# A change to a kernel

A Trainium2 kernel in raw Bass. Each change is traced through the code before it is run; then its result is given, and at the end why.

## The inputs

From the reference program:

~~~python
kernel_name = 'mk_adj_ffn_d2_adj_r2_054f98'
~~~

The reference program's inputs, by name, type and shape:

~~~text
x: float32 [64, 128, 128]
adj: int32 [64, 128, 128]
L0_gnn_W: float32 [128, 128]
L0_gnn_a: float32 [256]
L0_ffn_router_w1: float32 [128, 64]
L0_ffn_router_b1: float32 [64]
L0_ffn_router_w2: float32 [64, 6]
L0_ffn_router_b2: float32 [6]
L0_ffn_expert_w1: float32 [6, 128, 128]
L0_ffn_expert_b1: float32 [6, 128]
L0_ffn_expert_w2: float32 [6, 128, 128]
L0_ffn_expert_b2: float32 [6, 128]
L0_ffn_expert_w3: float32 [6, 128, 128]
L0_ffn_expert_b3: float32 [6, 128]
L1_gnn_W: float32 [128, 128]
L1_gnn_a: float32 [256, 1]
L1_ffn_Wr: float32 [128, 8]
L1_ffn_br: float32 [8]
L1_ffn_W1: float32 [8, 128, 256]
L1_ffn_b1: float32 [8, 256]
L1_ffn_W2: float32 [8, 256, 128]
L1_ffn_b2: float32 [8, 128]
L1_ffn_gamma: float32 [128]
L1_ffn_beta: float32 [128]
~~~

## The kernel

This version passes the check below. Parts that the changes do not touch are left out, as marked.

~~~python
import concourse.bass as bass
from concourse import mybir
F32 = mybir.dt.float32
F32R = mybir.dt.float32r
BF16 = mybir.dt.bfloat16
I32 = mybir.dt.int32
U32 = mybir.dt.uint32
ALU = mybir.AluOpType
ACT = mybir.ActivationFunctionType
AX = mybir.AxisListType.X
P = 128
NG = 64
GG = 4
N = NG // GG
GW = GG * P
E0 = 6
RH = 64
# ... lines 18 to 33 left out
LEAD = {"norm0": 3, "attn0": 2, "route": 1, "experts": 0, "attn1": -1, "pool": -2}
# ... lines 35 to 45 left out
def norm_stage(nc, name):
# ... lines 47 to 59 left out
    st["xn_ready"] = nc.alloc_semaphore(name + "_xn_ready")
# ... lines 61 to 71 left out
def norm_root(st, p, eps, minus_half, g, rstd_used):
    p.wait_ge(st["var_ready"], g + 1)
    p.tensor_tensor(st["vare"][:, :], st["mv"][:, :, 1], eps[:, :], ALU.add).then_inc(st["vare_ready"], 1)
    p.wait_ge(st["vare_ready"], g + 1)
    need(p, rstd_used, g)
    p.tensor_tensor(st["rstd"][:, :], st["vare"][:, :], minus_half[:, :], ALU.pow).then_inc(st["rstd_ready"], 1)
# ... lines 78 to 83 left out
def norm_apply_act(st, a, dst, src, g):
    a.wait_ge(st["shift_step"], 2 * g + 2)
    for t in range(GG):
        last = a.activation(dst(t), src(t), ACT.Identity, bias=st["shift"][:, t:t + 1],
                            scale=st["rstd"][:, t:t + 1])
    last.then_inc(st["xn_ready"], 1)
def norm_apply(st, v, dst, src, g):
# ... lines 91 to 94 left out
    last.then_inc(st["xn_ready"], 1)
def attn_stage(nc, name, bank, parts):
# ... lines 97 to 99 left out
    def sem(what):
        return nc.alloc_semaphore(name + "_" + what)
# ... lines 102 to 140 left out
    st["x_ready"] = sem("x_ready")
# ... lines 142 to 186 left out
def attn_act_rows(st, a, g):
    a.wait_ge(st["rows_done"], g + 1)
    need(a, st["z_done"], g)
    a.activation(st["rows"][:, :], st["bank"].bitcast(BF16)[:, 0:P], ACT.Copy).then_inc(st["rows_ready"], 1)
def attn_act_z(st, a, g):
    a.wait_ge(st["z_done"], g + 1)
    need(a, st["x_ready"], g)
    a.activation(st["lk"][:, :], st["bank"][:, :], ACT.Copy).then_inc(st["z_ready"], 1)
def attn_act_exp(st, a, g):
# ... lines 196 to 198 left out
    for t in range(GG):
        s = slice(t * P, (t + 1) * P)
        last = a.activation(st["pr"][:, s], st["lk"][:, s], ACT.Exp, bias=st["nm"][:, t:t + 1])
    last.then_inc(st["pr_ready"], 1)
def attn_act_prT(st, a, g):
    a.wait_ge(st["prT_done"], g + 1)
    need(a, st["x_ready"], g)
    a.activation(st["prT"][:, :], st["bank"][:, :], ACT.Copy).then_inc(st["prT_ready"], 1)
def attn_act_elu(st, a, g):
# ... lines 208 to 210 left out
    a.activation(st["lk"][:, :], st["lk"][:, :], ACT.Relu, bias=1.0, scale=-1.0).then_inc(st["yneg_ready"], 1)
# ... lines 212 to 237 left out
def attn_dve_negative(st, v, x, const_ready, g):
# ... lines 239 to 241 left out
    v.tensor_tensor(x[:, cols(g)], st["prT"][:, :], st["lk"][:, :], ALU.subtract).then_inc(st["x_ready"], 1)
# ... lines 243 to 252 left out
def attn_pool_negative(st, p, x, const_ready, g):
# ... lines 254 to 257 left out
    p.tensor_tensor(x[:, cols(g)], st["prT"][:, :], st["lk"][:, :], ALU.subtract).then_inc(st["x_ready"], 1)
def build(nc, A, out):
    def sb(name, shape, dt=F32):
        return nc.alloc_sbuf_tensor(name, shape, dt)
    def sem(name):
        return nc.alloc_semaphore(name)
    bank = [nc.alloc_psum_tensor("bank%d" % b, [P, GW], F32)[:, :] for b in range(4)]
    wide = nc.alloc_psum_tensor("wide", [P, 4 * GW], F32)
    bank += [wide[:, b * GW:(b + 1) * GW] for b in range(4)]
    b_h2, b_h1, b_out, b_pool, b_at0, b_parts, b_at1, b_misc = bank
# ... lines 268 to 272 left out
    late_z = [b_h2[:, lane[0]], b_out[:, lane[1]]]
    late_parts = [b_at0[:, 0:2 * STRIDE].rearrange("p (t c) -> p t c", t=2),
                  b_misc[:, 0:2 * STRIDE].rearrange("p (t c) -> p t c", t=2)]
# ... lines 276 to 285 left out
    minus_half = sb("minus_half", [P, GG])
    minus_one = sb("minus_one", [P, GG])
    eps = sb("eps", [P, GG])
# ... lines 289 to 292 left out
    at0 = attn_stage(nc, "at0", b_at0, at0_parts)
    at1 = attn_stage(nc, "at1", b_at1, at1_parts)
    rn = norm_stage(nc, "route")
# ... lines 296 to 298 left out
    xnTh = sb("xnTh", [P, 2, GW], F32R)
    xnTl = sb("xnTl", [P, 2, GW], F32R)
    rw1h = sb("rw1h", [P, RH], F32R)
    rw1l = sb("rw1l", [P, RH], F32R)
    rb1 = sb("rb1", [RH, 1])
    rh = sb("rh", [RH + 1, GW])
    rw2 = sb("rw2", [RH + 1, E0])
# ... lines 306 to 309 left out
    w2 = sb("w2", [P, E0, P])
    w3 = sb("w3", [P, E0, P])
    b1 = sb("b1", [P, E0])
    b2 = sb("b2", [P, E0])
# ... lines 314 to 361 left out
    hid = [at0["lk"], at0["pr"], p_xn, w2[:, 0:GG, :].rearrange("p a d -> p (a d)")]
# ... lines 363 to 371 left out
    small_loaded = sem("small_loaded")
# ... lines 373 to 389 left out
    xnTh_ready = sem("xnTh_ready")
    xnTl_ready = sem("xnTl_ready")
    rh_done = sem("rh_done")
    rh_ready = sem("rh_ready")
# ... lines 394 to 440 left out
    def rounds(eng, body, end=N - 4):
        for i in range(-3, 3):
            body(i, i)
        with eng.Fori(3, end, 2) as i:
            body(i, 3)
            body(i + 1, 4)
        for i in range(end + 1, N + 2):
            body(i, i)
    def chosen(engine, first, count):
        return nc.values_load_multi_w_load_instructions(
            gidx[0:1, bass.ds(first * 2, 2 * count)], engines=(engine,), min_val=0, max_val=E1 - 1,
            skip_runtime_bounds_check_because="clamped to these bounds where gidx is written")[1]
    def live(stage, i0, shift=0):
        return 0 <= i0 + LEAD[stage] + shift < N
    def last(i0):
        return i0 == N - 1 - LEAD["pool"]
    def newest(i, i0, stage):
        lead = LEAD[stage] + 1
# ... lines 459 to 461 left out
    with nc.Block() as block:
        @block.sync
        def _(sp):
            xg = A["x"].rearrange("(g t) p d -> g p t d", t=GG)
            ag = A["adj"].rearrange("(g t) p d -> g p t d", t=GG)
            def load_late():
                w2d = A["L1_ffn_W2"].rearrange("e (c f) d -> f e c d", c=FC)
                for c in range(FC):
                    sp.dma_start(W2[:, :, c * P:(c + 1) * P], w2d[:, :, c, :]).then_inc(late_loaded, 16)
                with nc.allow_non_contiguous_dma(reason="bias columns, once"):
                    for c in range(FC):
                        sp.dma_start(b1col[:, c, :], A["L1_ffn_b1"][:, c * P:(c + 1) * P].rearrange("e p -> p e"))\
                            .then_inc(late_loaded, 16)
                sp.dma_start(b2e[:, :], A["L1_ffn_b2"]).then_inc(late_loaded, 16)
                sp.dma_start(wr[:, :], A["L1_ffn_Wr"]).then_inc(late_loaded, 16)
                sp.dma_start(br[:, :], A["L1_ffn_br"].partition_broadcast(NG)).then_inc(late_loaded, 16)
                sp.dma_start(gamma[:, :], A["L1_ffn_gamma"].partition_broadcast(P)).then_inc(late_loaded, 16)
                sp.dma_start(beta[:, :], A["L1_ffn_beta"].partition_broadcast(P)).then_inc(late_loaded, 16)
# ... lines 480 to 495 left out
            sp.dma_start(at0["w"][:, 0:P], A["L0_gnn_W"]).then_inc(early_loaded, 16)
            sp.dma_start(at1["w"][:, 0:P], A["L1_gnn_W"]).then_inc(early_loaded, 16)
            def weights(g, par, ahead):
                settle(sp, const_ready)
                sp.wait_ge(wrow_ready, g + 1)
                sp.dma_start(w_dram[par].rearrange("e (t p) -> (e t) p", p=P), wrow[0:KW, :]).then_inc(w_stored, 16)
                settle(sp, const_ready)
                sp.wait_ge(w_stored, 16 * g + 16)
                for e in range(E0):
                    if e == 4:
                        ahead()
                    settle(sp, const_ready)
                    need(sp, h2w_ready, (g - 1) * E0 + e + 1)
                    sp.dma_start(wide_w[:, e, :], w_dram[par, e].partition_broadcast(P)).then_inc(w_loaded[e], 16)
            load(0, -1)
            load(1, 1)
            sp.wait_ge(b3_zero, 1)
# ... lines 513 to 518 stand in the diff
                    if i0 >= 1 - LEAD["norm0"] and live("norm0", i0, 1):
                        load(i + 4, i0 % 2)
                if live("route", i0):
                    weights(i + 1, (i0 + 1) % 2, ahead)
                else:
                    ahead()
            rounds(sp, body, N - 6)
            sp.wait_ge(h2w_ready, N * E0)
            sp.dma_start(w1r, A["L1_ffn_W1"].rearrange("e d f -> d e f")).then_inc(w1_resident, 16)
            def load_w1(g, par, first=0, count=GG):
                picked = chosen(mybir.EngineType.SP, GG * g + first, count)
                for t in range(first, first + count):
                    slot = GG * par + t
                    need(sp, up_done, GG * g + t + 1 - SLOT)
                    for k in range(2):
                        sp.dma_start(w1c[:, slot, k, :], A["L1_ffn_W1"][bass.ds(picked[2 * (t - first) + k], 1)]
# ... lines 535 to 555 left out
        def _(p):
# ... lines 557 to 566 left out
            p.memset(minus_half[:, :], -0.5).then_inc(const_ready, 1)
            p.memset(eps[:, :], EPS).then_inc(const_ready, 1)
# ... lines 569 to 578 left out
                p.affine_select(out=spread[:, :, :, :].rearrange("p w t d -> p (w t) d"),
                                in_=spread[:, :, :, :].rearrange("p w t d -> p (w t) d"),
                                compare_op=ALU.not_equal, fill=1.0, base=-q,
                                pattern=[[-16, 2 * GG], [0, P]], channel_multiplier=1).then_inc(spread_step, 1)
            def later_constants():
                p.memset(level[:, :, :], JUST_BELOW).then_inc(const_step, 1)
                p.memset(tilemark[:, :, :], 0.0).then_inc(const_step, 1)
                p.memset(wgt[:, :, :], 0.0).then_inc(const_step, 1)
                p.wait_ge(const_step, 6)
                p.affine_select(out=level[:, :, :], in_=level[:, :, :], compare_op=ALU.is_gt, fill=0.0, base=0,
                                pattern=[[1, E0], [-1, E0]], channel_multiplier=0).then_inc(level_ready, 1)
                p.affine_select(out=tilemark[:, :, :], in_=tilemark[:, :, :], compare_op=ALU.not_equal, fill=1.0,
                                base=0, pattern=[[-1, GG], [-GG, P // GG]], channel_multiplier=1)\
                    .then_inc(const_step, 1)
            def expert_numbers():
# ... lines 594 to 603 stand in the diff
                    attn_pool_split(at0, p, zero, N)
                if live("attn1", i0, -1) and not last(i0):
                    attn_pool_negative(at1, p, x, const_ready, i - 2)
                if live("attn1", i0) and i0 != N:
                    attn_pool_split(at1, p, zero, i - 1)
                if last(i0):
                    norm_root(rn, p, eps, minus_half, N, rn["xn_ready"])
                    p.wait_ge(rn["rstd_ready"], N + 1)
                    p.tensor_tensor(rn["shift0"][:, :], rn["mv"][:, :, 0], rn["rstd"][:, :], ALU.mult)\
                        .then_inc(rn["shift_step"], 1)
                    p.wait_ge(rn["shift_step"], 1)
                    p.tensor_tensor(rn["shift"][:, :], rn["shift0"][:, :], minus_one[:, :], ALU.mult)\
                        .then_inc(rn["shift_step"], 1)
                    p.tensor_copy(rstd3[:, (N - 1) * GG:N * GG], rn["rstd"][:, :])
                elif live("pool", i0):
                    g = i - 2
                    norm_root(pn, p, eps, minus_half, g, pn["xn_ready"])
                    norm_shift(pn, p, minus_one, g)
                    p.tensor_copy(rstd3[:, bass.ds(g * GG, GG)], pn["rstd"][:, :])
                if live("norm0", i0):
                    norm_root(at0["norm"], p, eps, minus_half, i + 3, at0["wh_ready"])
                if live("route", i0, 1) and i0 != -LEAD["route"]:
                    norm_root(rn, p, eps, minus_half, i + 2, rn["xn_ready"])
                if i0 == -LEAD["norm0"]:
                    later_constants()
                if i0 == 1 - LEAD["norm0"]:
# ... lines 630 to 633 left out
            def group(g, g0, par):
                if g0 > 1:
                    finish(g - 2, par)
                if g0 > 0:
                    norm_root(fn, p, eps, minus_half, g - 1, fn["xn_ready"])
# ... lines 639 to 642 left out
            def finish(g, par):
                p.wait_ge(fn["xn_ready"], g + 1)
# ... lines 645 to 649 left out
            with p.Fori(4, N - 1, 2) as g:
                group(g, 4, 0)
                group(g + 1, 5, 1)
            finish(N - 2, 0)
            norm_root(fn, p, eps, minus_half, N - 1, fn["xn_ready"])
        @block.scalar
        def _(a):
            with nc.allow_non_contiguous_dma(reason="bias columns, once"):
                a.dma_start(at0["a"][:, :], A["L0_gnn_a"].rearrange("(t p) -> p t", p=P)).then_inc(early_loaded, 16)
                a.dma_start(at1["a"][:, :], A["L1_gnn_a"].rearrange("(t p) a -> p (t a)", p=P))\
                    .then_inc(early_loaded, 16)
                a.dma_start(rb1[:, :], A["L0_ffn_router_b1"].unsqueeze(1)).then_inc(small_loaded, 16)
                a.dma_start(rw2[0:RH, :], A["L0_ffn_router_w2"]).then_inc(small_loaded, 16)
                a.dma_start(rw2[RH:RH + 1, :], A["L0_ffn_router_b2"].unsqueeze(0)).then_inc(small_loaded, 16)
                a.dma_start(b1[:, :], A["L0_ffn_expert_b1"].rearrange("e p -> p e")).then_inc(small_loaded, 16)
# ... lines 665 to 675 stand in the diff
                a.wait_ge(l2_done, n + 1)
                need(a, h2w_ready, n - 1)
                a.activation(h2[:, e % 2, :], b_h2[:, :], ACT.Relu, bias=b2[:, e:e + 1]).then_inc(h2_ready, 1)
            def relu1(n, e):
                a.wait_ge(l1_done, n + 1)
                a.activation(h1[:, e % 2, :], b_h1[:, :], ACT.Relu, bias=b1[:, e:e + 1]).then_inc(h1_ready, 1)
            def x_tile(g):
                return lambda t: x[:, bass.ds(g * GW + t * P, P)]
            def buf_tile(buf):
                return lambda t: buf[:, t * P:(t + 1) * P]
            def pooled(g):
                a.wait_ge(p_xnT_done, g + 1)
                for t in range(GG):
                    m = bass.ds(g * GG + t, 1)
                    last = a.activation(xnT3[:, bass.ds(g * GW + t * P, P)], b_pool[:, t * P:(t + 1) * P],
                                        ACT.Copy, accum_out=msum[:, m])
                last.then_inc(xnT3_ready, 1)
            def late_attention():
# ... lines 694 to 698 left out
                a.activation(at0["rows"][:, :], b_out.bitcast(BF16)[:, 0:P], ACT.Copy).then_inc(at0["rows_ready"], 1)
                for q in range(2):
                    a.wait_ge(at0["z_done"], N + 1 + q)
                    need(a, at0["x_ready"], N)
                    a.activation(at0["lk"][:, lane[q]], late_z[q], ACT.Copy).then_inc(at0["z_ready"], 1)
                for q in range(2):
                    a.wait_ge(at0["lk_ready"], N + 1 + q)
                    a.wait_ge(at0["nm_ready"], N + 1 + q)
                    for t in range(2 * q, 2 * q + 2):
                        c = slice(t * P, (t + 1) * P)
                        last_t = a.activation(at0["pr"][:, c], at0["lk"][:, c], ACT.Exp, bias=at0["nm"][:, t:t + 1])
# ... lines 710 to 713 left out
                for q in range(2):
# ... lines 715 to 717 left out
                    a.activation(at0["lk"][:, lane[q]], at0["lk"][:, lane[q]], ACT.Relu, bias=1.0, scale=-1.0)\
                        .then_inc(at0["yneg_ready"], 1)
            def body(i, i0):
                if i0 == N:
                    late_attention()
                if i0 >= N:
                    return
                run = live("experts", i0)
                if i0 == -LEAD["route"]:
                    a.wait_ge(small_loaded, SMALL)
                    a.wait_ge(split_step, 5)
                attn0, attn1, route, pool = (live(k, i0) for k in ("attn0", "attn1", "route", "pool"))
                n = i * E0
                if run and i0 > 0:
                    relu2(n, 0)
                if live("attn1", i0, -1):
# ... lines 734 to 773 stand in the diff
                    a.wait_ge(route_step, ROUTE * (i + 1) + 2)
                    a.activation(pe0[:, :, :], lgd[:, :, :], ACT.Exp).then_inc(pe0_ready, 1)
                if i0 == -LEAD["route"]:
                    route_exp()
# ... lines 778 to 784 stand in the diff
                    route_exp()
                if attn1:
                    attn_act_rows(at1, a, i - 1)
                if route:
                    a.wait_ge(route_step, ROUTE * (i + 1) + 5)
                    a.activation(pq[:, :, :], pd[:, :, :], ACT.Exp).then_inc(pq_ready, 1)
                if pool:
                    need(a, p_xnT_done, i - 2)
                    norm_apply_act(pn, a, buf_tile(p_xn), x_tile(i - 2), i - 2)
                if run:
                    relu2(n + 4, 4)
# ... lines 796 to 802 stand in the diff
                    relu1(n + 5, 5)
                if attn1:
                    attn_act_z(at1, a, i - 1)
                if pool:
                    pooled(i - 2)
                if live("attn0", i0, 1):
                    attn_act_xT(at0, a, i + 3)
# ... lines 810 to 815 stand in the diff
                if attn1:
                    attn_act_exp(at1, a, i - 1)
                if route:
                    g = i + 1
                    a.wait_ge(wrow_ready, g + 1)
                    need(a, l2_done, (g - 1) * E0 + 3)
                    a.activation(wrows[:, :], wrow[:, :], ACT.Copy).then_inc(wrow_high, 1)
                if i0 == -LEAD["route"]:
                    relu2(1, 1)
            rounds(a, body)
            a.wait_ge(msum_done, 2)
            a.activation(msum[:, NG - 2 * GG:NG], b_pool[:, 0:2 * GG], ACT.Copy).then_inc(msum_ready, 1)
            a.wait_ge(head_dve, 2)
            a.activation(hd[:, 3, :], hd[:, 0, :], ACT.Exp, bias=hd[:, 2, 0:1]).then_inc(head_act, 1)
# ... lines 830 to 839 left out
            def gelus(m, t, experts):
                a.wait_ge(up_done, m + 1)
                need(a, down_done, m - 3)
                for j in range(2 * FC):
                    k, c = j // FC, j % FC
                    s = slice(j * P, (j + 1) * P)
                    last = a.activation(hid[t][:, s], up_bank[t][:, s], ACT.Gelu,
                                        bias=b1col[:, c, bass.ds(experts[k], 1)])
# ... lines 848 to 854 left out
            def group(g, g0, par):
                picked = chosen(mybir.EngineType.Activation, GG * g, GG)
                if g0 == 0:
# ... lines 858 to 862 left out
                    a.activation(hd[:, 10, 2:4], eps[0:NG, 0:2], ACT.Gelu)
# ... lines 864 to 885 left out
        def _(v):
# ... lines 887 to 895 left out
            def split_w1():
                v.wait_ge(raw_loaded, RAW)
                v.memset(rh[RH:RH + 1, :], 1.0).then_inc(split_step, 1)
                raw = h1[:, :, :].rearrange("p a f -> p (a f)")[:, 0:E0 * P]
                v.tensor_copy(w1h[:, :], raw).then_inc(split_step, 1)
                v.tensor_copy(rw1h[:, :], h2[:, 0, 0:RH]).then_inc(split_step, 1)
                v.wait_ge(split_step, 3)
                v.tensor_tensor(w1l[:, :], raw, w1h[:, :].bitcast(F32), ALU.subtract).then_inc(split_step, 1)
                v.tensor_tensor(rw1l[:, :], h2[:, 0, 0:RH], rw1h[:, :].bitcast(F32), ALU.subtract)\
                    .then_inc(split_step, 1)
            def split_b3():
                v.wait_ge(small_loaded, SMALL)
                v.wait_ge(const_step, 7)
                v.wait_ge(level_ready, 1)
                v.tensor_reduce(rowtile[:, :], tilemark[:, :, :], AX, ALU.max).then_inc(split_step, 1)
                v.tensor_copy(b3h[:, :], b3[:, :]).then_inc(split_step, 1)
# ... lines 912 to 918 stand in the diff
            def x_tile(g):
                return lambda t: x[:, bass.ds(g * GW + t * P, P)]
            def buf_tile(buf):
                return lambda t: buf[:, t * P:(t + 1) * P]
            def make_mask(g, par):
                v.wait_ge(adj_loaded, 16 * g + 16)
                v.tensor_scalar(mask[:, cols(g)], adj_in[:, par, :], 0.0, MASKED, ALU.is_le, ALU.mult)\
                    .then_inc(mask_ready, 1)
            def weigh(n, g, e):
                v.wait_ge(h2_ready, n + 1)
                v.wait_ge(w_loaded[e], 16 * g + 16)
                need(v, l3_done, n - 1)
                v.tensor_tensor(h2w[:, e % 2, :], h2[:, e % 2, :], wide_w[:, e, :], ALU.mult).then_inc(h2w_ready, 1)
            def route_first(g):
                base = ROUTE * g
                v.wait_ge(lg_done, g + 1)
                lg = b_misc[:, 0:GG * E0].rearrange("p (t e) -> p t e", t=GG)
# ... lines 936 to 980 left out
            def weight_rows(g):
# ... lines 982 to 985 left out
                v.tensor_copy(wrow[:, :], b_misc[0:KB, 0:P]).then_inc(wrow_ready, 1)
            def weight_low(g):
                v.wait_ge(wrow_high, g + 1)
                low = slice(32, 32 + KW)
                v.tensor_tensor(wrows[low, :], wrow[low, :], wrows[low, :].bitcast(F32), ALU.subtract)\
                    .then_inc(wrow_low, 1)
            def measure(st, g, source_ready, value, src=None):
                settle(v, const_ready)
                v.wait_ge(source_ready, value)
                need(v, st["var_ready"], g)
                norm_measure(st, v, src or x_tile(g), g, st["xn_ready"] if st in (rn, pn) else st["rstd_ready"])
            def late_attention():
                v.wait_ge(l3_done, N * E0)
                v.wait_ge(at1["x_ready"], N - 2)
                v.tensor_tensor(xe[:, 1 - N % 2, :], b_out[:, :], x[:, cols(N - 1)], ALU.add).then_inc(x_experts_ready, 1)
                measure(at1["norm"], N - 1, x_experts_ready, N, lambda t: xe[:, 1 - N % 2, t * P:(t + 1) * P])
# ... lines 1002 to 1018 left out
                measure(pn, N - 2, at1["x_ready"], N - 1)
# ... lines 1020 to 1031 left out
                for q in range(2):
                    xh = slice((N - 1) * GW + 2 * q * P, (N - 1) * GW + 2 * (q + 1) * P)
                    v.wait_ge(at0["elu_ready"], N + 1 + q)
                    v.wait_ge(at0["yneg_ready"], N + 1 + q)
                    v.tensor_tensor(x[:, xh], at0["prT"][:, lane[q]], at0["lk"][:, lane[q]], ALU.subtract)\
                        .then_inc(at0["x_ready"], 1)
                measure(rn, N, at0["x_ready"], N + 2, x_tile(N - 1))
                v.wait_ge(r_xnT_done, N)
                norm_apply(pn, v, buf_tile(r_xn), x_tile(N - 2), N - 2)
                v.wait_ge(p_xnT_done, N - 2)
                norm_apply(rn, v, buf_tile(p_xn), x_tile(N - 1), N)
            def body(i, i0):
                if i0 == N:
                    late_attention()
                if i0 >= N:
                    return
# ... lines 1048 to 1065 stand in the diff
                    v.wait_ge(l3_done, i * E0)
                    need(v, at1["x_ready"], i - 2)
                    v.tensor_tensor(xe[:, (i0 + 1) % 2, :], b_out[:, :], x[:, cols(i - 1)], ALU.add)\
                        .then_inc(x_experts_ready, 1)
                if live("attn1", i0, -1):
                    attn_dve_y(at1, v, i - 2)
                if attn1:
                    measure(at1["norm"], i - 1, x_experts_ready, i, lambda t: xe[:, (i0 + 1) % 2, t * P:(t + 1) * P])
                def route_low(g, par):
                    v.wait_ge(xnTh_ready, g + 1)
                    v.tensor_tensor(xnTl[:, par, :], b_misc[:, :], xnTh[:, par, :].bitcast(F32),
                                    ALU.subtract).then_inc(xnTl_ready, 1)
                if run and i0 > 0:
                    weigh(n, i, 0)
                if route and i0 != 0:
                    route_low(i + 1, (i0 + 1) % 2)
                if run and i0 > 0:
# ... lines 1083 to 1095 stand in the diff
                if live("norm0", i0) and i0 != -LEAD["route"]:
                    make_mask(i + 3, (i0 + 1) % 2)
                if i0 == -LEAD["attn0"]:
                    split_b3()
                if pool:
# ... lines 1101 to 1113 stand in the diff
                if i0 == -LEAD["route"]:
                    measure(at0["norm"], 2, x_loaded, 16 * 3)
                    make_mask(2, 0)
                if attn0:
                    attn_dve_positive(at0, v, x[:, cols(i + 2)], const_ready, i + 2)
                    attn_dve_negative(at0, v, x, const_ready, i + 2)
                if run:
                    weigh(n + 4, i, 4)
                if attn1:
                    attn_dve_max(at1, v, i - 1)
                if live("route", i0, 1) and i0 != -LEAD["route"]:
                    measure(rn, i + 2, at0["x_ready"], i + 3)
                if route and i0 != -LEAD["route"]:
                    weight_rows(i + 1)
                if run:
                    weigh(n + 5, i, 5)
# ... lines 1130 to 1139 left out
            step(v.scalar_tensor_tensor(h(0), b_misc[0:NG, 0:E1], 1.0 / P, br[:, :], ALU.mult, ALU.add))
# ... lines 1141 to 1148 left out
            step(v.reciprocal(h(5), b_misc[0:NG, 0:E1]))
# ... lines 1150 to 1160 left out
            v.tensor_scalar(gidx[0:1, 0:2 * NG].rearrange("p (m k) -> p k m", k=2),
                            b_misc[0:1, 0:2 * NG].rearrange("p (k m) -> p k m", k=2),
# ... lines 1163 to 1175 left out
            v.tensor_copy(gatesT[:, :], b_misc[0:E1, GW // 2:GW // 2 + NG]).then_inc(bmix_step, 1)
# ... lines 1177 to 1179 left out
            v.tensor_copy(bmix[:, :], b_misc[0:NG, GW // 2 + NG:GW // 2 + NG + P]).then_inc(bmix_step, 1)
            def tail_sum(g, par):
# ... lines 1182 to 1198 left out
                norm_measure(fn, v, buf_tile(sm[par]), g, fn["xn_ready"])
# ... lines 1200 to 1275 left out
        def _(pe):
# ... lines 1277 to 1280 left out
            def busy_fill(i0, count):
                if -LEAD["attn0"] <= i0 < 0:
                    busy(b_pool, count)
# ... lines 1284 to 1297 left out
            def layer1(n, g, par, e):
                ws = slice(e * P, (e + 1) * P)
                pe.matmul(b_h1[:, :], w1h[:, ws], xnTh[:, par, :], start=True, stop=False)
                pe.matmul(b_h1[:, :], w1l[:, ws], xnTh[:, par, :], start=False, stop=False)
                pe.matmul(b_h1[:, :], w1h[:, ws], xnTl[:, par, :], start=False, stop=True)\
                    .then_inc(l1_done, 1)
            def layer2(n, e):
                pe.wait_ge(h1_ready, n + 1)
                need(pe, h2_ready, n)
                pe.matmul(b_h2[:, :], w2[:, e, :], h1[:, e % 2, :], start=True, stop=True).then_inc(l2_done, 1)
            def bias3(g):
                pe.wait_ge(wrow_low, g + 1)
                need(pe, x_experts_ready, g)
                pe.matmul(b_out[:, :], wrows[:, :], b3x[:, :, :].rearrange("p t d -> p (t d)"), start=True, stop=False,
                          skip_group_check=True)
            def layer3(n, e):
                pe.wait_ge(h2w_ready, n + 1)
                for t in range(GG):
                    s = slice(t * P, (t + 1) * P)
                    last = pe.matmul(b_out[:, s], h2w[:, e % 2, s], w3[:, e, :], start=False,
                                     stop=(e == E0 - 1), skip_group_check=True)
                last.then_inc(l3_done, 1)
            def weights_transpose(g):
                pe.wait_ge(route_step, ROUTE * (g + 1))
                pe.transpose(b_misc[0:KB, 0:P], wgt[:, :, :].rearrange("p r c -> p (r c)")[:, 0:KB], ident[:, :])\
                    .then_inc(wrow_done, 1)
            def route_transpose(i, i0):
                pe.wait_ge(rn["xn_ready"], i + 2)
                need(pe, wrow_ready, i + 1)
                for t in range(GG):
# ... lines 1328 to 1339 stand in the diff
                for t in range(GG):
                    last = pe.matmul(b_misc[:, t * E0:(t + 1) * E0], rh[:, t * P:(t + 1) * P], rw2[:, :],
                                     start=True, stop=True)
                last.then_inc(lg_done, 1)
            def pool_transpose(i, i0):
                g = i - 2
                pe.wait_ge(pn["xn_ready"], g + 1)
                need(pe, xnT3_ready, g)
                for t in range(GG):
                    q = slice(t * P, (t + 1) * P)
                    last = pe.transpose(b_pool[:, q], p_xn[:, q], ident[:, :])
                last.then_inc(p_xnT_done, 1)
            def late_attention():
                layer3(N * E0 - 1, E0 - 1)
# ... lines 1354 to 1368 left out
                pe.transpose(b_out.bitcast(BF16)[:, 0:P], at0["src"][:, :], identb[:, :]).then_inc(at0["rows_done"], 1)
# ... lines 1370 to 1399 left out
                pool_sums(rn, N - 1, N + 1, 2, GG)
# ... lines 1401 to 1408 left out
            def body(i, i0):
# ... lines 1410 to 1413 left out
                run = live("experts", i0)
                attn0, attn1, route, pool = (live(k, i0) for k in ("attn0", "attn1", "route", "pool"))
                par = i0 % 2
                n = i * E0
                if i0 == -LEAD["attn0"]:
                    pe.wait_ge(spread_step, 6)
                    pe.wait_ge(ones_ready, 2)
                if i0 == -LEAD["route"]:
                    pe.wait_ge(small_loaded, SMALL)
                    pe.wait_ge(split_step, 5)
                if i0 == 0:
                    pe.wait_ge(split_step, 12)
                if run and i0 > 0:
                    layer2(n, 0)
                if live("attn1", i0, -1):
# ... lines 1429 to 1439 stand in the diff
                if attn0:
# ... lines 1441 to 1497 stand in the diff
                    attn_pe_scores(at1, pe, identb, mask, spread, i - 1)
                if run:
                    layer3(n + 3, 3)
                if pool:
                    pool_transpose(i, i0)
                if i0 == -LEAD["route"]:
                    layer2(0, 0)
                    weights_transpose(0)
                    layer1(1, 0, 1 - par, 1)
                if live("attn0", i0, 1):
                    busy_fill(i0, 5 if i0 < -LEAD["route"] else 0)
                    if i0 == -LEAD["norm0"]:
                        pe.wait_ge(wc_ready, 1)
                        attn_pe_transpose_x(at0, pe, ident, x, 0, x_loaded, 16)
# ... lines 1512 to 1514 left out
                    busy_fill(i0, 3 if i0 < -LEAD["route"] else 0)
                if route and i0 != -LEAD["route"]:
                    weights_transpose(i + 1)
                if run:
                    layer2(n + 5, 5)
                if live("experts", i0, 1) and run:
                    pe.wait_ge(xnTl_ready, i + 2)
                    layer1(n + 6, i + 1, 1 - par, 0)
                if run:
                    layer3(n + 4, 4)
                if live("attn0", i0, 1):
                    need(pe, at0["y_ready"], newest(i, i0, "attn0"))
                    attn_pe_project(at0, pe, i + 3)
                if i0 == -LEAD["route"]:
                    layer2(1, 1)
            rounds(pe, body)
            pe.wait_ge(late_loaded, LATE)
            def last_transposes(st, normed, src, bank):
                pe.wait_ge(st["xn_ready"], normed)
# ... lines 1534 to 1539 left out
            pe.matmul(b_misc[0:NG, 0:E1], msum[:, :], wr[:, :], start=True, stop=True).then_inc(head_pe, 1)
            last_transposes(rn, N + 1, p_xn, b_at0)
            pe.wait_ge(head_dve, 5)
            pe.matmul(b_misc[0:NG, 0:E1], ones[0:NG, 0:NG], hd[:, 4, :], start=True, stop=True)\
# ... lines 1544 to 1546 left out
            for k in range(2):
                last_t = pe.matmul(b_misc[0:1, k * NG:(k + 1) * NG], pairs[:, 2 + k:3 + k], ident[0:NG, 0:NG],
# ... lines 1549 to 1553 left out
            def gates_rows():
                pe.wait_ge(bmix_step, E1 + 1)
                pe.matmul(b_misc[0:E1, GW // 2:GW // 2 + NG], gates[:, 0, :], ident[0:NG, 0:NG], start=True,
# ... lines 1557 to 1560 left out
            def bias_rows():
                pe.wait_ge(bmix_step, E1 + 2)
                pe.matmul(b_misc[0:NG, GW // 2 + NG:GW // 2 + NG + P], gatesT[:, :], b2e[:, :], start=True, stop=True,
# ... lines 1564 to 1611 left out
_INS = ["x", "adj", "L0_gnn_W", "L0_gnn_a", "L0_ffn_router_w1", "L0_ffn_router_b1", "L0_ffn_router_w2",
        "L0_ffn_router_b2", "L0_ffn_expert_w1", "L0_ffn_expert_b1", "L0_ffn_expert_w2", "L0_ffn_expert_b2",
        "L0_ffn_expert_w3", "L0_ffn_expert_b3", "L1_gnn_W", "L1_gnn_a", "L1_ffn_Wr", "L1_ffn_br",
# ... lines 1615 to 1629 left out
~~~

## The check

Each version is built for the chip and then run in the instruction-level simulator with its race detector on. The run must end, and the outputs must be finite and agree with the reference within bounds. A version can fail by a data race, a semaphore race, a deadlock, NaN or inf, wrong values, a read of memory that it has not written, or a refusal by the build. The simulator fills memory that was never written with NaN and refuses most reads of bytes that still belong to an earlier tile.

## Change 1, to the kernel above

~~~diff
--- before.py
+++ after.py
@@ -513,6 +513,10 @@
             for q in range(3):
                 sp.dma_start(b3[32 * q:32 * q + KW, :],
                              A["L0_ffn_expert_b3"].unsqueeze(1).broadcast_to([E0, GG, P])).then_inc(small_loaded, 16)
+            with nc.allow_non_contiguous_dma(reason="bias columns, once"):
+                sp.dma_start(b2[:, :], A["L0_ffn_expert_b2"].rearrange("e p -> p e")).then_inc(small_loaded, 16)
+            sp.dma_start(w2[:, :, :], A["L0_ffn_expert_w2"].rearrange("e d h -> d e h")).then_inc(small_loaded, 16)
+            sp.dma_start(w3[:, :, :], A["L0_ffn_expert_w3"].rearrange("e d h -> d e h")).then_inc(small_loaded, 16)
             load_late()
             def body(i, i0):
                 def ahead():
@@ -594,10 +598,10 @@
                 for e in range(E1):
                     p.memset(expert[:, e:e + 1], float(e)).then_inc(bmix_step, 1)
             def body(i, i0):
+                if i0 == 0:
+                    norm_root(rn, p, eps, minus_half, 1, rn["xn_ready"])
                 if live("attn0", i0):
                     attn_pool_split(at0, p, zero, i + 2)
-                if i0 == 0:
-                    norm_root(rn, p, eps, minus_half, 1, rn["xn_ready"])
                 if live("attn1", i0):
                     norm_root(at1["norm"], p, eps, minus_half, i - 1, at1["wh_ready"])
                 if i0 == N:
@@ -665,11 +669,6 @@
                 a.dma_start(h2[:, 0, 0:RH], A["L0_ffn_router_w1"]).then_inc(raw_loaded, 16)
                 a.dma_start(h1[:, :, :].rearrange("p a f -> p (a f)")[:, 0:E0 * P],
                             A["L0_ffn_expert_w1"].rearrange("e d h -> d e h")).then_inc(raw_loaded, 16)
-                a.dma_start(b2[:, :], A["L0_ffn_expert_b2"].rearrange("e p -> p e")).then_inc(small_loaded, 16)
-                a.dma_start(w2[:, :, :], A["L0_ffn_expert_w2"].rearrange("e d h -> d e h"))\
-                    .then_inc(small_loaded, 16)
-                a.dma_start(w3[:, :, :], A["L0_ffn_expert_w3"].rearrange("e d h -> d e h"))\
-                    .then_inc(small_loaded, 16)
             a.wait_ge(const_ready, 5)
             a.activation(at0["nm"][:, :], eps[:, :], ACT.Copy)
             def relu2(n, e):
@@ -734,40 +733,45 @@
                     attn_act_prT(at1, a, i - 2)
                 if run and i0 > 0:
                     relu1(n + 1, 1)
-                if attn0:
-                    attn_act_rows(at0, a, i + 2)
-                if i0 == 0:
-                    relu1(2, 2)
                 def route_high(g, par):
                     a.wait_ge(r_xnT_done, g + 1)
                     need(a, l1_done, (g - 1) * E0)
                     a.activation(xnTh[:, par, :], b_misc[:, :], ACT.Copy).then_inc(xnTh_ready, 1)
-                if route and i0 != 0:
+                if i0 == 0:
+                    relu1(2, 2)
+                    relu2(2, 2)
+                if i0 == -LEAD["route"]:
+                    route_high(0, 0)
+                if attn0:
+                    attn_act_rows(at0, a, i + 2)
+                if route and i0 > 0:
                     route_high(i + 1, (i0 + 1) % 2)
+                if i0 == 0:
+                    route_high(1, 1)
+                    relu1(3, 3)
                 if run and i0 > 0:
                     relu2(n + 1, 1)
                 if live("attn1", i0, -1):
                     attn_act_elu(at1, a, i - 2)
                 if attn0:
                     attn_act_z(at0, a, i + 2)
-                def route_relu(g):
+                def route_relu(g, of=b_misc):
                     a.wait_ge(rh_done, g + 1)
                     need(a, lg_done, g)
-                    a.activation(rh[0:RH, :], b_misc[0:RH, :], ACT.Relu, bias=rb1[:, :]).then_inc(rh_ready, 1)
+                    a.activation(rh[0:RH, :], of[0:RH, :], ACT.Relu, bias=rb1[:, :]).then_inc(rh_ready, 1)
                 if run and i0 > 0:
                     relu1(n + 2, 2)
-                if i0 == 0:
-                    route_high(1, 1)
                 if attn1:
                     attn_act_xT(at1, a, i - 1)
-                if run:
+                if run and i0 > 0:
                     relu2(n + 2, 2)
-                if route and i0 != 0:
-                    route_relu(i + 1)
-                if run:
+                if route:
+                    route_relu(i + 1, b_out if i0 == -LEAD["route"] else b_misc)
+                if run and i0 > 0:
                     relu1(n + 3, 3)
                 if i0 == 0:
-                    route_relu(1)
+                    relu2(3, 3)
+                    relu1(4, 4)
                 if attn0:
                     attn_act_exp(at0, a, i + 2)
                 def route_exp():
@@ -778,7 +782,7 @@
                     relu1(0, 0)
                 if attn0:
                     attn_act_prT(at0, a, i + 2)
-                if run:
+                if run and i0 > 0:
                     relu2(n + 3, 3)
                     relu1(n + 4, 4)
                 if route and i0 != -LEAD["route"]:
@@ -796,7 +800,6 @@
                 if i0 == -LEAD["route"]:
                     a.wait_ge(wrow_done, 1)
                     a.activation(wrow[:, :], b_misc[0:KB, 0:P], ACT.Copy).then_inc(wrow_ready, 1)
-                    relu2(0, 0)
                 if attn0:
                     attn_act_elu(at0, a, i + 2)
                 if run:
@@ -810,6 +813,7 @@
                 if run:
                     relu2(n + 5, 5)
                 if i0 == -LEAD["route"]:
+                    relu2(0, 0)
                     relu1(1, 1)
                 elif live("experts", i0, 1):
                     relu1(n + 6, 0)
@@ -912,7 +916,9 @@
                 v.wait_ge(split_step, 7)
                 v.tensor_tensor(b3l[:, :], b3[:, :], b3h[:, :].bitcast(F32), ALU.subtract).then_inc(split_step, 1)
                 v.wait_ge(split_step, 8)
-                for t in range(GG):
+                place_b3(0, 2)
+            def place_b3(first, end):
+                for t in range(first, end):
                     v.tensor_scalar(b3x[0:64, t, :], b3h[0:64, :].bitcast(F32), rowtile[0:64, t:t + 1], None, ALU.mult)
                     v.tensor_scalar(b3x[64:KB, t, :], b3l[64:KB, :], rowtile[64:KB, t:t + 1], None, ALU.mult)\
                         .then_inc(split_step, 1)
@@ -1048,18 +1054,21 @@
                 run = live("experts", i0)
                 n = i * E0
                 attn0, attn1, route, pool = (live(k, i0) for k in ("attn0", "attn1", "route", "pool"))
+                if i0 == 0:
+                    measure(rn, 1, at0["x_ready"], 2)
+                    weight_low(0)
                 if attn0:
                     attn_dve_wh(at0, v, i + 2)
                 if i0 == -LEAD["attn0"]:
                     split_w1()
                 if i0 == 0:
-                    measure(rn, 1, at0["x_ready"], 2)
-                    weight_low(0)
                     weigh(0, 0, 0)
                     weigh(1, 0, 1)
                 if route:
                     need(v, r_xnT_done, i + 1)
                     norm_apply(rn, v, buf_tile(r_xn), x_tile(i + 1), i + 1)
+                if i0 == -LEAD["route"]:
+                    place_b3(2, GG)
                 if live("route", i0, -1) and i0 != 0:
                     weight_low(i)
                 if live("experts", i0, -1):
@@ -1083,13 +1092,14 @@
                     weigh(n + 1, i, 1)
                 if i0 == 0:
                     route_low(1, 1)
+                    weigh(2, 0, 2)
                 if live("attn1", i0, -1):
                     attn_dve_positive(at1, v, xe[:, i0 % 2, :], const_ready, i - 2)
                 if attn0:
                     attn_dve_max(at0, v, i + 2)
                 if live("norm0", i0) and i0 != -LEAD["route"]:
                     measure(at0["norm"], i + 3, x_loaded, 16 * (i + 3) + 16)
-                if run:
+                if run and i0 > 0:
                     weigh(n + 2, i, 2)
                 if attn1:
                     attn_dve_wh(at1, v, i - 1)
@@ -1101,13 +1111,15 @@
                     measure(pn, i - 2, at1["x_ready"], i - 1)
                 if route:
                     route_first(i + 1)
+                if i0 == 0:
+                    weigh(3, 0, 3)
                 if route:
                     route_rank(i + 1)
                 if i0 == -LEAD["route"]:
                     route_weights(0)
                 if attn0:
                     attn_dve_y(at0, v, i + 2)
-                if run:
+                if run and i0 > 0:
                     weigh(n + 3, i, 3)
                 if route and i0 != -LEAD["route"]:
                     route_weights(i + 1)
@@ -1328,12 +1340,13 @@
                     q = slice(t * P, (t + 1) * P)
                     last = pe.transpose(b_misc[:, q], r_xn[:, q], ident[:, :])
                 last.then_inc(r_xnT_done, 1)
-            def route_hidden(g, par):
+            def route_hidden_high(g, par, to=b_misc):
                 pe.wait_ge(xnTh_ready, g + 1)
+                pe.matmul(to[0:RH, :], rw1h[:, :], xnTh[:, par, :], start=True, stop=False)
+                pe.matmul(to[0:RH, :], rw1l[:, :], xnTh[:, par, :], start=False, stop=False)
+            def route_hidden_low(g, par, to=b_misc):
                 pe.wait_ge(xnTl_ready, g + 1)
-                pe.matmul(b_misc[0:RH, :], rw1h[:, :], xnTh[:, par, :], start=True, stop=False)
-                pe.matmul(b_misc[0:RH, :], rw1l[:, :], xnTh[:, par, :], start=False, stop=False)
-                pe.matmul(b_misc[0:RH, :], rw1h[:, :], xnTl[:, par, :], start=False, stop=True)\
+                pe.matmul(to[0:RH, :], rw1h[:, :], xnTl[:, par, :], start=False, stop=True)\
                     .then_inc(rh_done, 1)
             def route_logits(g):
                 pe.wait_ge(rh_ready, g + 1)
@@ -1429,11 +1442,13 @@
                     attn_pe_transpose_probs(at1, pe, ident, i - 2)
                 if live("experts", i0, -1):
                     layer3(n - 1, E0 - 1)
-                if run:
-                    if i0 == 0:
-                        layer1(n + 2, i, par, 2)
-                    else:
-                        layer1(n + 1, i, par, 1)
+                if i0 == 0:
+                    layer1(2, 0, 0, 2)
+                    bias3(0)
+                    layer3(0, 0)
+                    layer2(2, 2)
+                elif run:
+                    layer1(n + 1, i, par, 1)
                 if live("attn1", i0, -1):
                     need(pe, at0["wh_ready"], newest(i, i0, "attn0"))
                     attn_pe_aggregate(at1, pe, i - 2)
@@ -1441,57 +1456,69 @@
                     if i0 == -LEAD["attn0"]:
                         pe.wait_ge(spread_step, 6)
                     busy_fill(i0, 12)
+                    if i0 == -LEAD["route"]:
+                        route_transpose(i, i0)
                     attn_pe_rows(at0, pe, identb, i + 2)
-                    busy_fill(i0, 3)
-                if route and i0 != 0:
+                    busy_fill(i0, 3 if i0 == -LEAD["attn0"] else 0)
+                if route and i0 >= 0:
                     route_transpose(i, i0)
+                if i0 == -LEAD["route"]:
+                    route_hidden_high(0, 0, b_out)
+                if i0 == 0:
+                    layer1(3, 0, 0, 3)
+                    layer3(1, 1)
                 if run and i0 > 0:
                     layer2(n + 1, 1)
                 if attn0:
                     pe.wait_ge(mask_ready, i + 3)
                     attn_pe_scores(at0, pe, identb, mask, spread, i + 2)
-                if run:
-                    if i0 > 0:
-                        layer1(n + 2, i, par, 2)
+                if run and i0 > 0:
+                    layer1(n + 2, i, par, 2)
                     bias3(i)
                 if attn1:
                     attn_pe_transpose_x(at1, pe, ident, xe[:, (i0 + 1) % 2, :], i - 1, x_experts_ready, i)
-                if i0 == 0:
-                    route_transpose(0, 0)
-                if run:
+                if run and i0 > 0:
                     layer3(n, 0)
-                if route and i0 != 0:
-                    busy_fill(i0, 3)
-                    route_hidden(i + 1, 1 - par)
-                    if i0 == -LEAD["route"]:
-                        layer1(0, 0, 1 - par, 0)
-                if run:
+                if route and i0 >= 0:
+                    pe.wait_ge(xnTl_ready, i + 2)
+                    route_hidden_high(i + 1, 1 - par)
+                    route_hidden_low(i + 1, 1 - par)
+                if i0 == -LEAD["route"]:
+                    route_hidden_low(0, 0, b_out)
+                    layer1(0, 0, 1 - par, 0)
+                if run and i0 > 0:
                     layer2(n + 2, 2)
                     layer1(n + 3, i, par, 3)
                 if i0 == 0:
-                    route_hidden(1, 1)
+                    layer2(3, 3)
+                    layer1(4, 0, 0, 4)
                 if attn1:
                     need(pe, at1["y_ready"], newest(i - 1, i0 - 1, "attn1"))
                     attn_pe_project(at1, pe, i - 1)
-                if run:
+                if run and i0 > 0:
                     layer3(n + 1, 1)
                 if route:
                     route_logits(i + 1)
+                if i0 == 0:
+                    layer3(2, 2)
+                    layer2(4, 4)
                 if attn0:
                     busy_fill(i0, 16 if i0 == -LEAD["attn0"] else 0)
                     attn_pe_transpose_probs(at0, pe, ident, i + 2)
                     busy_fill(i0, 3)
-                if run:
+                if run and i0 > 0:
                     layer2(n + 3, 3)
                     layer1(n + 4, i, par, 4)
+                if i0 == 0:
+                    layer1(5, 0, 0, 5)
                 if attn1:
                     attn_pe_rows(at1, pe, identb, i - 1)
-                if run:
+                if run and i0 > 0:
                     layer3(n + 2, 2)
                 if attn0:
                     need(pe, at1["wh_ready"], newest(i, i0, "attn1"))
                     attn_pe_aggregate(at0, pe, i + 2)
-                if run:
+                if run and i0 > 0:
                     layer2(n + 4, 4)
                     layer1(n + 5, i, par, 5)
                 if attn1:
~~~

### Trace

1. Hunks in order.
- SP: `b2`, `w2`, `w3` loads arrive after the `b3` loads, on `small_loaded`.
- Pool: at i0 == 0, `norm_root(rn, ..., 1)` moves ahead of `attn_pool_split(at0, ..., i + 2)`.
- ACT: the three loads leave. Expert relus 2, 3 and 4 of group 0 are regrouped, `route_high(0, 0)` moves before `attn_act_rows`, `route_relu` takes a source bank (`b_out` at i0 = -1), and `relu2(0, 0)` moves later.
- DVE: `split_b3` now places tiles 0 and 1 and `place_b3(2, GG)` runs at i0 = -1. `measure(rn, 1)` and `weight_low(0)` move first at i0 = 0; `weigh(2)` and `weigh(3)` are re-placed.
- PE: `route_hidden` is split in high and low parts with a target bank. Group 0's layers get an order of their own at i0 = 0, and `route_transpose` moves earlier at i0 = -1.

2. Loads. Do the counts still meet SMALL? Three increments of 16 leave ACT and three arrive on SP, so the total is unchanged. ACT and PE wait `small_loaded, SMALL` at i0 = -1 and DVE waits for it in `split_b3`. The wait is for the full total, so mixing two issuing queues cannot satisfy it early. `b2` keeps its non-contiguous permission. SP issues these after `sp.wait_ge(b3_zero, 1)`; the incrementing line is left out, but that wait stood before the `b3` loads already, which SMALL also counts. Closed.

3. `b3x`. `split_step` goes 5 after `split_w1`, then 7 and 8, then 10 from `place_b3(0, 2)` at i0 = -2, and 12 from `place_b3(2, GG)` at i0 = -1. `bias3(0)` first reads `b3x` at i0 = 0, behind `pe.wait_ge(split_step, 12)`. The reads of `rowtile`, `b3h`, `b3l` in the later half follow `v.wait_ge(split_step, 8)` on the same engine. Closed.

4. Round -1, indices. In PE, par = (-1) % 2 = 1. ACT writes `xnTh[:, 0]`, DVE `route_low(0, 0)` writes `xnTl[:, 0]`, and PE reads par 0 in both route halves and in `layer1(0, 0, 1 - par, 0)`. They agree.

5. Round -1, banks. PE transposes r_xn into `b_misc`; ACT waits `r_xnT_done` 1 and copies it; DVE waits `xnTh_ready` 1 before reading the same bank, so the two readers do not collide. The high matmuls now start after `xnTh_ready` alone, while DVE may still read `b_misc`. Is that a bank conflict? The target is `b_out`, a separate 128x512 fp32 tensor, one 2 KiB bank. The low matmul waits `xnTl_ready` 1 and ends the group with `rh_done`. `route_logits(0)` next writes `b_misc`, behind `rh_ready` 1, which follows `rh_done`, hence both readers. Closed.

6. The group in `b_out` stays open across `attn_pe_scores(at0, ...)`. Does anything clear its written bits? The Trainium skill's PSUM page says a first matmul clears its own bank's quadrants only. The attention stage was built on `b_at0` and at0_parts; the definition of the latter is left out. The printed matmuls in between do not target `b_out`. The next printed writer of `b_out` is `bias3(0)` at i0 = 0, after PE has passed `rh_ready` 1, so ACT's read is over. It uses start=True, so the router's remains do not add in.

7. Round -1, waiting cycle. PE: `route_transpose` (rn xn_ready 1), rows, high, scores, low, `layer1(0)`, logits, probabilities, aggregate, `layer2(0)`, `weights_transpose(0)`, `layer1(1)`, transpose x, project, `layer2(1)`. ACT: `route_high(0)`, rows, z, `route_relu(0)`, exp, `route_exp`, `relu1(0)`, prT, the `pq` Exp, wrow copy, elu, xT, `relu2(0)`, `relu1(1)`, `wrow_high`, `relu2(1)`. DVE: wh, `norm_apply(rn, 0)`, `place_b3`, `route_low(0)`, max and the routing. The mean and root for group 0 came at i0 = -2, through `live("route", i0, 1)`. ACT's late `relu2(0)` is wanted only by `need(pe, h2_ready, n)` in `layer2(1)`, the last PE item. No cycle appears in the printed parts.

8. `layer1` has no wait for a free `b_h1`. Does the new order keep a guard? At i0 = 0 PE issues layer1(2), bias3, layer3(0), layer2(2), rows, route_transpose, layer1(3), layer3(1), scores, hidden(1), layer2(3), layer1(4), logits(1), layer3(2), layer2(4), probabilities, layer1(5). Each layer1(k) stands after layer2(k - 1), which waits `h1_ready` k, that is relu1(k - 1) done with the bank. For k = 2 the guard is `layer2(1, 1)` at the end of round -1. The overwrite of `h1[k % 2]` by relu1(k) waits `l1_done` k + 1; matmuls complete in program order by the tensor engine page, so layer2(k - 2) is finished. Closed.

9. `b_h2` and its consumers. layer2(k) needs `h2_ready` k; relu2(k) needs `h2w_ready` k - 1; weigh(k) needs `l3_done` k - 1. For k = 2: layer2 waits h1_ready 3 and h2_ready 2; relu2(2) waits l2_done 3 and h2w_ready 1; weigh(2) waits h2_ready 3 and l3_done 1, which layer3(0) supplies. Increment order stays 0, 1, 2, 3, 4, 5 on each engine.

10. Round 0, cycle. ACT: relu1(2), relu2(2), rows, route_high(1), relu1(3), z, route_relu(1), relu2(3), relu1(4), exp, route_exp. DVE: measure(rn, 1), weight_low(0), wh, weigh(0), weigh(1), norm_apply(rn, 1), route_low(1), weigh(2), max, route_first(1), weigh(3), rank.
- bias3(0) wants wrow_low 1: ACT made wrow_high at the end of round -1, and DVE answers before wh.
- route_transpose wants norm_apply(1): that follows weigh(1), which wants h2_ready 2 from round -1.
- layer2(3) wants relu1(3), issued before z. ACT's z wants scores, which PE issues ahead of hidden(1).
- logits(1) wants route_relu(1), before relu2(3) on ACT; layer2(3) is already issued then.
- layer3(2) wants weigh(2), ahead of `route_first(1)` on DVE; layer2(4) wants relu1(4) and h2_ready 4, neither waiting for anything later on PE. weigh(3) wants layer3(1).
- ACT's exp wants DVE's max, ahead of route_first.
All meet.

11. Pool. `norm_root(rn, ..., 1)` waits var_ready 2 from DVE's `measure(rn, 1, at0["x_ready"], 2)`, now first in DVE's round. x_ready 2 came from `attn_dve_negative` at i0 = -1. Is DVE behind `attn_pool_split(at0, 2)` there? Neither measure nor weight_low(0) names it, and the split is next on Pool. Closed.

12. `b_misc` in round 0: transposes wait wrow_ready 1; hidden(1) waits xnTl_ready 2 before its first start=True write, and ACT's copy precedes that. Relu reads `b_misc`, matching the default target. Parity is 1 on all three engines.

13. Steady trips, i0 = 3 and 4, and the round with i0 = 15. `route and i0 >= 0`, `run and i0 > 0` and `elif run` give the former order: layer1(n + 1), rows, route_transpose, layer2(n + 1), scores, layer1(n + 2), bias3(i). The removed busy_fill calls are inactive for i0 >= 0. Route is false at 15, so no group 16 is routed.

14. The riskiest new access is the router's hidden layer in `b_out`, closed by `pe.wait_ge(rh_ready, g + 1)` before `bias3(0)`. Each printed hand-off keeps its guard and no cycle was found; most of the attention helpers' bodies stay unseen. The forecast is a pass.

Verdict before the run: it passes the check (chance of passing: 86 in 100).

### Result

The version passed the check. It also gave the right result on a Trainium2 chip.

## Why change 1 passed

A near version failed with a data race:

~~~text
PsumBankConflict: PSUM bank conflict (core 0): PE WRITE(wide) and the earlier DVE READ(wide) both use PSUM bank 7, partitions 0-31, and nothing orders them: the earlier instruction is DVE instruction #111 and engine PE is only synchronized with DVE instructions through #110.
Prior Instruction I-3431 : DVE TensorTensor wait:S[xnTh_ready]>=2 out=[dt.float32r@xnTl_set+512:[[1024, 128], [1, 512]]] in=[dt.float32@wide_set+1536:[[2048, 128], [1, 512]], dt.float32@xnTh_set+512:[[1024, 128], [1, 512]]] op=AluOpType.subtract  update:S[xnTl_ready]++1
[cut]
~~~

From that version to this one:

~~~diff
--- before.py
+++ after.py
@@ -1481,4 +1481,5 @@
                     layer3(n, 0)
                 if route and i0 >= 0:
+                    pe.wait_ge(xnTl_ready, i + 2)
                     route_hidden_high(i + 1, 1 - par)
                     route_hidden_low(i + 1, 1 - par)
~~~

The place that could most easily have broken is bank 7, `b_misc`, at i0 = 0. For group 1, ACT copies it into `xnTh`. DVE then subtracts, reading the same bank in `route_low`. PE next writes `b_misc[0:RH, :]` with the router's hidden matmul.

`route_hidden_high` itself waits only for `xnTh_ready`, which says that ACT's copy is done and nothing about DVE. The line `pe.wait_ge(xnTl_ready, i + 2)` before it asks for 2 here. DVE's subtract makes that increment, so its read is over.

The near version lacks only that line, since `route_hidden_low` waits after two matmuls have written. Its message names a DVE TensorTensor waiting `xnTh_ready` >= 2, reading `wide` at 1536 (`b_misc`) and incrementing `xnTl_ready`. PE was synchronized with DVE only through #110, one short of #111. The PE instruction is not named; likely it is the first high matmul.

In round -1 the high half needs no such wait, because its target is `b_out`, another bank.

The deciding rule is that two engines' accesses to one bank and quadrant must be ordered. The message shows it, and the Trainium skill's PSUM page states it for the chip. The near version on a chip: not run.

The trace in hindsight. The forecast was right. Step 12 decided it: "hidden(1) waits xnTl_ready 2 before its first start=True write". Step 5 had already put the DVE read beside the high matmuls and closed round -1 by the separate bank.

Step 7 is false in "is wanted only by `need(pe, h2_ready, n)` in `layer2(1)`". `weigh(0, 0, 0)` also waits for `h2_ready` 1, in round 0 on DVE, and no cycle follows.

Step 14 ranked `b_out` as the riskiest access, while the near fault lay in `b_misc`.

Steps 2, 6, 7 and 10 leaned on left-out lines: the `b3_zero` increment, the targets of the attention helpers, and their waits. The pass settles those doubts for the simulator, and the right result on the chip agrees.

To carry over. When a helper that waited for two readers of a PSUM bank is split so that its first matmuls wait for one, check each call and its target bank: a call that writes a bank and quadrant still being read needs a wait that shows the other reader done before the first matmul.
